# A change to a kernel

A Trainium2 kernel in Tile. Each change is traced through the code before it is run; then its result is given, and at the end why.

## The inputs

From the reference program:

~~~python
kernel_name = 'mk_adaln_ffn_d1_seqx_r4_c95fc1'
~~~

The reference program's inputs, by name, type and shape:

~~~text
x: float32 [32, 64, 1024]
itok_B_8_3872: int32 [32]
L0_cond_log_dt: float32 [64]
L0_cond_C: float32 [64, 64, 2]
L0_cond_log_A_real: float32 [64, 64]
L0_cond_A_imag: float32 [64, 64]
L0_cond_D: float32 [64]
L0_ffn_gate_qweight: int32 [128, 2752]
L0_ffn_gate_scales: float16 [8, 2752]
L0_ffn_gate_zeros: int32 [8, 344]
L0_ffn_up_qweight: int32 [128, 2752]
L0_ffn_up_scales: float16 [8, 2752]
L0_ffn_up_zeros: int32 [8, 344]
L0_ffn_down_qweight: int32 [344, 1024]
L0_ffn_down_scales: float16 [22, 1024]
L0_ffn_down_zeros: int32 [22, 128]
~~~

## The kernel

This version passes the check below.

~~~python
from contextlib import ExitStack, nullcontext
import numpy as np
import concourse.bass as bass
import concourse.tile as tile
from concourse import mybir
from concourse._compat import with_exitstack
F32 = mybir.dt.float32
F16 = mybir.dt.float16
F8 = mybir.dt.float8e4
I32 = mybir.dt.int32
I8 = mybir.dt.int8
U8 = mybir.dt.uint8
AF = mybir.ActivationFunctionType
ALU = mybir.AluOpType
SIZE = {F32: 4, I32: 4, F16: 2}
PSUM = bass.MemoryType.PSUM
DRAM = bass.MemoryType.DRAM
B, H, L, N = 32, 64, 1024, 64
INTER = 2752
GH, GI = 8, 22
NT = 43
GU_CHUNKS = [(0, 512), (512, 512), (1024, 512), (1536, 512), (2048, 512), (2560, 192)]
KSCALE = 64.0
MAGIC = 12582912.0
LOW_NIBBLES = 0x0F0F0F0F
UNPACK_SPLIT_NS, UNPACK_NIBBLE_NS = 900, 600
RATES = {"first": (0.15, 2.6), "pairs": 0.27, "late": 2.2}
LAG_LIMIT = 3000.0
LOG2E = 1.4426950408889634
LN2_HI = 0.693359375
LN2_LO = -2.12194440e-4
TWO_PI = 6.283185307179586
EXPM1 = (0.00139338, 0.00836325, 0.04166646, 0.16666577, 0.5, 1.0)
def split_bits(v, *bits):
    parts = []
    for b in bits:
        e = np.floor(np.log2(abs(v)))
        q = 2.0 ** (e - b + 1)
        p = np.floor(v / q) * q
        parts.append(float(p))
        v -= p
    return parts + [float(np.float32(v))]
C1, C2, C3 = split_bits(TWO_PI, 8, 8)
NCONST = 108
def shape_constants():
    c = np.zeros((128, NCONST), np.float32)
    c[:, 0:32] = np.arange(32)
    c[:, 32:64] = 32 * np.arange(32)
    c[:64, 64], c[64:, 64] = 0.0, -0.25
    c[:64, 65], c[64:, 65] = -0.25, 0.0
    c[:64, 66], c[64:, 66] = 2.0, -2.0
    c[:, 76] = 1.0
    c[:, 68:76] = np.arange(128)[:, None] + 128 * np.arange(8)[None, :]
    return c
def head_coefficients(nc, side, co, temp, prm, sgn, h0, nh):
    t = lambda n=1: temp([128, n, nh], F32) if n > 1 else temp([128, nh], F32)
    ts, tt, stt = nc.vector.tensor_scalar, nc.vector.tensor_tensor, nc.vector.scalar_tensor_tensor
    gt, gs = side.tensor_tensor, side.tensor_scalar
    hs = slice(h0, h0 + nh)
    wide = lambda a: a.unsqueeze(1).to_broadcast([128, 2, nh])
    def expm1_parts(x):
        n = x.shape[1] if len(x.shape) == 3 else 1
        k, r, q, p2 = t(n), t(n), t(n), t(n)
        ts(k, x, LOG2E, MAGIC, ALU.mult, ALU.add)
        ts(k, k, -MAGIC, None, ALU.add)
        stt(r, k, -LN2_HI, x, ALU.mult, ALU.add)
        stt(r, k, -LN2_LO, r, ALU.mult, ALU.add)
        ts(p2.bitcast(I32), k, 127.0, 8388608.0, ALU.add, ALU.mult)
        ts(q, r, EXPM1[0], None, ALU.mult)
        for c in EXPM1[1:]:
            stt(q, q, c, r, ALU.add, ALU.mult)
        return q, p2
    ex = t(2)
    ts(ex, prm[:, 0:2, hs], -87.0, 88.0, ALU.max, ALU.min)
    q, p2 = expm1_parts(ex)
    stt(ex, q, 1.0, p2, ALU.add, ALU.mult)
    ea, dt = ex[:, 0], ex[:, 1]
    aim, c2 = prm[:, 2, hs], prm[:, 3:5, hs]
    na, wh, wl = (co[k][:, hs] for k in ("na", "wh", "wl"))
    w, m = t(), t()
    stt(na, ea, -1.0, dt, ALU.mult, ALU.mult)
    tt(w, aim, dt, ALU.mult)
    yield
    ts(wh, w, 1.0 / TWO_PI, MAGIC / 8192.0, ALU.mult, ALU.add)
    ts(wh, wh, -MAGIC / 8192.0, None, ALU.add)
    stt(wl, wh, -C1, w, ALU.mult, ALU.add)
    stt(wl, wh, -C2, wl, ALU.mult, ALU.add)
    stt(wl, wh, -C3, wl, ALU.mult, ALU.add)
    ts(m, wh, MAGIC, -MAGIC, ALU.add, ALU.add)
    tt(wh, wh, m, ALU.subtract)
    ts(wl, wl, 1.0 / TWO_PI, None, ALU.mult)
    fr, sn, sh = t(), t(), t()
    tt(fr, wh, wl, ALU.add)
    ts(fr, fr, 0.5, -0.5, ALU.min, ALU.max)
    a2, m2, d, p, q2, wri, sd, wa, wb = t(), t(), t(), t(2), t(2), t(2), t(2), t(2), t(2)
    gt(a2, ea, ea, ALU.mult)
    gt(m2, aim, aim, ALU.mult)
    gt(d, a2, m2, ALU.add)
    gt(p, c2, wide(ea), ALU.mult)
    gt(q2, c2, wide(aim), ALU.mult)
    gt(wri[:, 0], q2[:, 1], p[:, 0], ALU.subtract)
    gt(wri[:, 1], q2[:, 0], p[:, 1], ALU.add)
    yield
    nc.scalar.activation(sh, fr, AF.Sin, scale=3.1415925)
    nc.scalar.activation(sn, fr, AF.Sin, scale=6.283185)
    nc.vector.reciprocal(d, d)
    gs(sd[:, 0], d, sgn, None, ALU.mult)
    gs(sd[:, 1], d, 2.0, None, ALU.mult)
    gt(wa, wri, sd, ALU.mult)
    gt(wb[:, 0], wri[:, 1], sd[:, 0], ALU.mult)
    gt(wb[:, 1], wri[:, 0], sd[:, 1], ALU.mult)
    x2 = t()
    ts(x2, na, -87.0, None, ALU.max)
    q, p2 = expm1_parts(x2)
    em, e = t(), t()
    tt(em, q, p2, ALU.mult)
    stt(e, q, 1.0, p2, ALU.add, ALU.mult)
    stt(em, p2, -1.0, em, ALU.add, ALU.add)
    cm, n0, n1 = t(), t(), t()
    stt(cm, sh, -2.0, sh, ALU.mult, ALU.mult)
    stt(n0, cm, 1.0, em, ALU.add, ALU.mult)
    tt(n1, e, sn, ALU.mult)
    tt(n0, n0, cm, ALU.add)
    ab = co["ab"][:, :, hs]
    tt(wa, wa, wide(n0), ALU.mult)
    tt(wb, wb, wide(n1), ALU.mult)
    tt(ab[:, 0], wa[:, 0], wb[:, 0], ALU.add)
    tt(ab[:, 1], wa[:, 1], wb[:, 1], ALU.subtract)
    yield
def decay_tables(nc, pool, co, cst, h0):
    xd = pool.tile([128, 8, 64], F32, name=f"xd{h0 // 8}", bufs=1, tag=f"xd{h0 // 8 % 4}")
    for h in range(8):
        nc.scalar.activation(xd[:, h, :], cst[:, 0:64], AF.Exp, scale=co["na"][:, h0 + h:h0 + h + 1])
    return xd
def decay_tables_wide(nc, pool, co, cst, h0, nh):
    xd = pool.tile([128, nh, 64], F32, name=f"xw{nh}")
    for h in range(0, nh, 8):
        nc.gpsimd.tensor_tensor(
            xd[:, h:h + 8], co["na"][:, h0 + h:h0 + h + 8].unsqueeze(2).to_broadcast([128, 8, 64]),
            cst[:, 0:64].unsqueeze(1).to_broadcast([128, 8, 64]), ALU.mult)
    yield
    nc.scalar.activation(xd, xd, AF.Exp)
    yield [xd[:, h:h + 8] for h in range(0, nh, 8)]
def phase_tables(nc, side, pool, co, cst, h0, nh):
    ts, tt, stt = nc.vector.tensor_scalar, nc.vector.tensor_tensor, nc.vector.scalar_tensor_tensor
    hs = slice(h0, h0 + nh)
    idx = cst[:, 0:64].unsqueeze(1).to_broadcast([128, nh, 64])
    per = lambda a, n: a[:, hs].unsqueeze(2).to_broadcast([128, nh, n])
    t = lambda name, n: pool.tile([128, nh, n], F32, name=name)
    off1, off2 = cst[:, 64:65], cst[:, 65:66]
    ph, pl = t("ph", 64), t("pl", 64)
    tt(ph, per(co["wh"], 64), idx, ALU.mult)
    side.tensor_tensor(pl, per(co["wl"], 64), idx, ALU.mult)
    r1, r2 = t("r1", 64), t("r2", 32)
    ts(r1, ph, off1, MAGIC, ALU.add, ALU.add)
    ts(r2, ph[:, :, 32:], off2, MAGIC, ALU.add, ALU.add)
    stt(r1, r1, MAGIC, ph, ALU.subtract, ALU.subtract)
    stt(r2, r2, MAGIC, ph[:, :, 32:], ALU.subtract, ALU.subtract)
    stt(r1, r1, off1, pl, ALU.subtract, ALU.subtract)
    stt(r2, r2, off2, pl[:, :, 32:], ALU.subtract, ALU.subtract)
    for r in (r1, r2):
        nc.scalar.activation(r, r, AF.Sin, scale=3.1415925)
    for r in (r1, r2):
        sq_op = nc.scalar.activation(r, r, AF.Square, scale=1.4142135623730951)
    return r1, r2, sq_op
def kernel_factors(nc, pool, co, xd, s1, s2, h0, nh):
    tt, stt = nc.vector.tensor_tensor, nc.vector.scalar_tensor_tensor
    per = lambda a: a[:, h0:h0 + nh].unsqueeze(2).to_broadcast([128, nh, 32])
    t = lambda name: pool.tile([128, 8, 32], F32, name=name, bufs=2)[:, :nh, :]
    e1, e2 = t("e1t"), t("e2t")
    stt(e2, s1[:, :, :32], 1.0, xd[:, :, :32], ALU.subtract, ALU.mult)
    stt(e1, s1[:, :, 32:], 1.0, per(co["ab"][:, 0]), ALU.subtract, ALU.mult)
    stt(s2, s2, 1.0, per(co["ab"][:, 1]), ALU.subtract, ALU.mult)
    tt(e1, e1, s2, ALU.add)
    last = tt(e1, e1, xd[:, :, 32:], ALU.mult)
    return e1, e2, last
class ScratchPool:
    def __init__(self, take):
        self.take = take
    def tile(self, shape, dtype, name):
        return self.take(shape, dtype, name)
class Core:
    def __init__(self, ctx, tc, io):
        self.tc, self.nc, self.io = tc, tc.nc, io
        pool = lambda name, **k: ctx.enter_context(tc.tile_pool(name=name, **k))
        self.keep = pool("keep", bufs=1)
        self.cv = pool("cv", bufs=2)
        self.fw = pool("fw", bufs=2)
        self.up_stack = ctx.enter_context(ExitStack())
        self.up = self.up_stack.enter_context(tc.tile_pool(name="up", bufs=2, side="right"))
        self.dram = pool("dram", bufs=1, space=DRAM)
        self.ps_a = pool("ps_a", bufs=2, space=PSUM)
        self.ps_b_stack, self.ps_b, self.ps_mode = ExitStack(), None, None
        ctx.enter_context(self.ps_b_stack)
        self.banks("single")
        self.lag = 0.0
        self.kpad = self.dram.tile([H, 2, 1152], F16, name="kpad")
        self.dm, self.known = {}, set()
        self.marks = {}
        self.sg, self.t0, self.us, self.raw = {}, {}, {}, {}
        keep = self.keep
        self.wgu = [[keep.tile([128, GH, min(w, 2688 - w0)], F8, name=f"w{which}{w0}") for w0, w in GU_CHUNKS]
                    for which in range(2)]
        self.wmix = keep.tile([128, GH, 128], F8, name="wmix")
        self.x = [[keep.tile([128, 8, 512], F16, name=f"x{k}{b}") for k in "hl"] for b in range(2)]
        self.ihl = keep.tile([128, 21, 2, 512], F16, name="ihl")
        self.ic = [keep.tile([128, 512], F16, name=f"ic{b}") for b in range(2)]
        self.spill = self.dram.tile([21, 128, 2, 512], F16, name="spill")
    def banks(self, mode):
        if self.ps_mode != mode:
            self.ps_b_stack.close()
            self.ps_b = self.ps_b_stack.enter_context(
                self.tc.tile_pool(name="ps_b_" + mode, bufs={"pair": 2, "single": 4}[mode], space=PSUM))
            self.ps_mode = mode
    def psum(self, name, place="a"):
        if place == "a":
            return self.ps_a.tile([128, 2, 512], F32, name=name, tag="a")
        shape = [128, 2, 512] if self.ps_mode == "pair" else [128, 1, 512]
        return self.ps_b.tile(shape, F32, name=name, tag="b")
    def pool_first(self, out, a, b, op):
        with self.tc.high_priority(offset=300):
            self.nc.gpsimd.tensor_tensor(out, a, b, op)
    def dve(self, ns):
        self.lag = max(-LAG_LIMIT, min(LAG_LIMIT, self.lag + ns))
    def act(self, ns):
        self.lag = max(-LAG_LIMIT, min(LAG_LIMIT, self.lag - ns))
    def scratch(self, tiles):
        spaces = [[t.rearrange("p g t -> p (g t)") if len(t.shape) == 3 else t.rearrange("p g k t -> p (g k t)"), 0]
                  for t in tiles]
        def take(shape, dt, name=None):
            n = 1
            for d in shape[1:]:
                n *= d
            size = n * SIZE[dt] // 2
            for sp in spaces:
                if sp[1] + size <= sp[0].shape[1]:
                    v = sp[0][:shape[0], sp[1]:sp[1] + size].bitcast(dt)
                    sp[1] += size
                    if len(shape) == 3:
                        v = v.rearrange("p (a b) -> p a b", b=shape[2])
                    return v
            raise ValueError(name)
        return take
    def after(self, key):
        return self.tc.issue_after(self.marks[key]) if key in self.marks else nullcontext()
    def mark(self, key, inst):
        self.marks[key] = inst.ins
    def load_params(self, take):
        nc, io = self.nc, self.io
        self.prm = take([128, 5, H], F32)
        nc.sync.dma_start(self.prm, io["prm"])
        self.cst = self.keep.tile([128, NCONST], F32, name="cst")
        nc.sync.dma_start(self.cst, io["cst"])
    def load_small(self):
        nc, io, take = self.nc, self.io, self.take
        self.lens = take([128, B], I32)
        nc.sync.dma_start(self.lens, io["lens"])
        self.sgu = take([128, NT, GH], F16)
        nc.sync.dma_start(self.sgu, io["sgu"])
        self.sdn = take([128, GH, GI], F16)
        nc.sync.dma_start(self.sdn, io["sdn"])
    def masks(self):
        nc = self.nc
        lf = self.take([128, B], F32)
        nc.vector.tensor_copy(lf, self.lens)
        self.mask = self.keep.tile([128, 8, B], F32, name="mask")
        nc.vector.tensor_tensor(
            self.mask,
            self.cst[:, 68:76].unsqueeze(2).to_broadcast([128, 8, B]),
            lf.unsqueeze(1).to_broadcast([128, 8, B]),
            ALU.is_lt,
        )
        nc.vector.tensor_scalar(self.mask, self.mask, 1.0 / KSCALE, None, ALU.mult)
    def scale_ratios(self, s16, nt, g, name, last_factor):
        nc, keep = self.nc, self.keep
        ratio = keep.tile([128, nt, g - 1], F32, name=name + "r")
        last = keep.tile([128, nt], F32, name=name + "l")
        s, z = self.take([128, nt, g], F32), self.take([128, nt, g], F32)
        nc.scalar.copy(s, s16)
        for t0, t1, p0, p1, f in last_factor:
            nc.scalar.mul(last[p0:p1, t0:t1], s[p0:p1, t0:t1, g - 1], f)
        nc.vector.tensor_scalar(z, s, 0.0, 2.0 ** -60, ALU.is_equal, ALU.mult)
        nc.vector.tensor_tensor(s, s, z, ALU.add)
        for t0 in range(0, nt, 11):
            t1 = min(nt, t0 + 11)
            nc.vector.reciprocal(z[:, t0:t1], s[:, t0:t1])
        nc.vector.tensor_tensor(ratio, s[:, :, : g - 1], z[:, :, 1:], ALU.mult)
        return ratio, last
    def make_kernel(self, pool, e1, e2, h0, nh):
        nc = self.nc
        q = self.psum("kq")[:32, 0, :32 * nh].rearrange("p (h n) -> p h n", n=32)
        nc.tensor.matmul(q, self.cst[0:1, 76:108], self.dm[h0 // 16][:, h0 % 16:h0 % 16 + nh], start=True, stop=False, skip_group_check=True)
        for h in range(nh):
            nc.tensor.matmul(q[:, h, :], e1[:, h, :], e2[:, h, :], start=False, stop=(h == nh - 1),
                             skip_group_check=True)
        kb = pool.tile([32, 2, 8, 32], F16, name="kb", bufs=2)[:, :, :nh, :]
        nc.scalar.activation(kb[:, 0], q, AF.Copy, scale=KSCALE)
        nc.vector.scalar_tensor_tensor(kb[:, 1], q, KSCALE, kb[:, 0], ALU.mult, ALU.subtract)
        for k in range(2):
            (nc.scalar if h0 < 8 else nc.sync).dma_start(
                self.kpad[h0:h0 + nh, k, 128:].rearrange("h (a b) -> a h b", b=32), kb[:, k])
        self.known.update(range(h0, h0 + nh))
    def taps(self, pool, h0):
        if h0 // 16 not in self.dm:
            dm = pool.tile([1, 16, 32], F32, name="dm") if h0 >= 32 else self.take([1, 16, 32], F32)
            self.nc.sync.dma_start(dm, self.io["dpad"][:, h0:h0 + 16, :])
            self.dm[h0 // 16] = dm
    def group(self, pool, h0, nh, xd, tables=None):
        nc, co = self.nc, self.co
        side = nc.vector
        self.taps(pool, h0)
        s1, s2, sq_op = phase_tables(nc, side, tables or pool, co, self.cst, h0, nh)
        self.mark(("sq", h0), sq_op)
        self.dve(3900)
        self.act(3000)
        yield
        e1, e2, last = kernel_factors(nc, pool, co, xd[:, h0 % 8:h0 % 8 + nh], s1, s2, h0, nh)
        self.mark(("e", h0), last)
        self.dve(2100)
        self.factors = e1, e2
        yield
        self.make_kernel(pool, e1, e2, h0, nh)
        yield
    def groups(self, pool, tables, starts):
        steps = decay_tables_wide(self.nc, tables, self.co, self.cst, starts[0], 8 * len(starts))
        next(steps)
        for _ in range(4):
            yield
        with self.after("act"):
            xds = next(steps)
        self.act(2000 * len(xds))
        yield
        for h0, xd in zip(starts, xds):
            yield from self.group(pool, h0, 8, xd)
    def conv_fetch(self, k):
        self.raw[k] = [self.take([128, 32 * B], d) for d in (F32, F16, F16)]
        self.us[k] = [r.rearrange("p (c h b) -> p c h b", h=4, b=B) for r in self.raw[k]]
        self.nc.sync.dma_start(self.raw[k][0], self.io["xF"][k])
    def conv_split(self, k, after):
        u, uh, ul = self.us[k]
        with self.after(("sq", after)):
            self.nc.scalar.copy(uh, u)
        with self.after(("e", after)):
            self.nc.vector.tensor_tensor(ul, u, uh, ALU.subtract)
        self.us[k] = uh, ul
    def conv_load(self, h0):
        nc = self.nc
        u = self.cv.tile([128, 8, 4, B], F32, name="u", bufs=1)
        nc.sync.dma_start(u.rearrange("p c h b -> p (c h b)"), self.io["xF"][h0 // 4])
        uh = self.cv.tile([128, 8, 4, B], F16, name="uh")
        ul = self.cv.tile([128, 8, 4, B], F16, name="ul")
        nc.vector.tensor_copy(uh, u)
        self.dve(600)
        self.pool_first(ul, u, uh, ALU.subtract)
        return uh, ul
    def toeplitz(self, h):
        halves = lambda t: t.rearrange("p (k l) -> p k l", k=2)
        if h < 8 or h == 15:
            j = h % 15
            t0 = halves(self.wgu[j % 2][1 + j // 2].rearrange("p g w -> p (g w)").bitcast(F16))
        elif 11 <= h < 15:
            t0 = halves(self.raw[h - 11][0].bitcast(F16))
        else:
            t0 = self.cv.tile([128, 2, L], F16, name="t0", bufs=3)
        self.nc.sync.dma_start(
            t0, bass.AP(self.kpad.tensor, self.kpad.offset + h * 2304 + 1, ap=[[1, 128], [1152, 2], [1, L]])
        )
        return t0
    def conv_head(self, hh):
        nc = self.nc
        h = hh % 16
        for k in range(hh, hh + 4):
            if k // 4 not in self.us and k // 16 == hh // 16:
                self.us[k // 4] = self.conv_load(4 * (k // 4))
        for k in range(hh, hh + (16 if hh < 16 else 3)):
            if k not in self.t0 and k // 16 == hh // 16 and k in self.known:
                self.t0[k] = self.toeplitz(k)
        uh, ul = self.us[hh // 4]
        t0 = self.t0[hh]
        if h % 2 == 0:
            self.cq = self.psum("cq", "b" if hh < 16 else "a")[:, 0].rearrange("p (c h b) -> p c h b", h=2, b=B)
        q = self.cq
        for d in range(8):
            for k, (lw, uu) in enumerate(((0, uh), (0, ul), (1, uh))):
                nc.tensor.matmul(
                    q[:, d:, h % 2, :], t0[:, lw, 128 * d:128 * d + 128], uu[:, 0:8 - d, h % 4, :],
                    start=(d == 0 and k == 0 and h % 2 == 0), stop=(d == 7 and k == 2 and h % 2 == 1),
                    skip_group_check=True,
                )
            yield
        if h % 2 == 1:
            ts = slice(32 * (h - 1), 32 * (h + 1))
            y = self.cv.tile([128, 8, 2, B], F32, name="y", bufs=2)
            yv = y.rearrange("p g h b -> p g (h b)")
            xh, xl = self.x[hh // 16 % 2]
            with self.tc.high_priority(offset=100), nullcontext():
                nc.vector.tensor_tensor(y, q, self.mask.unsqueeze(2).to_broadcast([128, 8, 2, B]), ALU.mult)
                nc.scalar.copy(xh[:, :, ts], yv)
                split = nc.vector if h == 15 else nc.gpsimd
                split.tensor_tensor(xl[:, :, ts], yv, xh[:, :, ts], ALU.subtract)
            self.dve(660)
            self.act(570)
    def conv(self, blk):
        for h in range(16):
            yield from self.conv_head(16 * blk + h)
    def unpack(self, src, zsrc, dst, rows, w):
        nc, up = self.nc, self.up
        ts = nc.vector.tensor_scalar
        p = up.tile([128, 512], I32, name="upk_p")[:rows, :w]
        nc.sync.dma_start(p, src)
        z = up.tile([128, 2, 64], I32, name="upk_z")[:rows, :, :w // 8]
        nc.sync.dma_start(z[:, 0], zsrc)
        yield
        a = up.tile([128, 2, 512], I32, name="upk_a", bufs=1)[:rows, :, :w]
        m = up.tile([128, 8, 512], F8, name="upk_m")[:rows, :, :w]
        ts(z[:, 1], z[:, 0], 4, None, ALU.logical_shift_right)
        ts(z, z, LOW_NIBBLES, -1, ALU.bitwise_and, ALU.bitwise_xor)
        ts(a[:, 0], p, LOW_NIBBLES, None, ALU.bitwise_and)
        ts(a[:, 1], p, 4, LOW_NIBBLES, ALU.logical_shift_right, ALU.bitwise_and)
        self.dve(UNPACK_SPLIT_NS * w / 512)
        yield
        minus = z.bitcast(I8)
        for j in range(8):
            q = a[:, j % 2].bitcast(U8).rearrange("p (c e b) -> p e c b", e=2, b=4)[:, :, :, j // 2]
            out = m[:, j, :].rearrange("p (c e) -> p e c", e=2)
            nc.vector.tensor_tensor(out, q, minus, ALU.add, saturate=False)
            self.dve(UNPACK_NIBBLE_NS * w / 512)
            if j % 2 == 1 and j < 7:
                yield
        nc.sync.dma_start(dst.rearrange("(r j) w -> r j w", j=8), m)
    def unpack_gu(self, which, w0, w):
        md = self.dram.tile([L, w], F8, name=f"m{which}{w0}")
        yield from self.unpack(
            self.io["qgu"][which, :, w0:w0 + w], self.io["zgu"][which, :, w0 // 8:(w0 + w) // 8], md, 128, w)
        load = lambda d, a, b: self.nc.sync.dma_start(d, md[:, a:b].rearrange("(g p) w -> p g w", p=128))
        full = min(w, 2688 - w0)
        load(self.wgu[which][w0 // 512], 0, full)
        if full < w:
            load(self.wmix[:, :, 64 * which:64 * which + 64], full, w)
    def unpack_dn(self, i, w0, w):
        rows = (128, 128, 88)[i]
        md = self.dram.tile([rows * 8, w], F8, name=f"md{i}_{w0}")
        yield from self.unpack(
            self.io["qdn"][128 * i:128 * i + rows, w0:w0 + w],
            self.io["zdn"][128 * i:128 * i + rows, w0 // 8:(w0 + w) // 8], md, rows, w)
        ng = rows * 8 // 128
        wd = self.wd[i][w0 // 512]
        self.nc.sync.dma_start(wd[:, 0:ng], md[:ng * 128, :].rearrange("(g p) w -> p g w", p=128))
        if i == 2:
            for half in range(2):
                self.nc.sync.dma_start(wd[64 * half:64 * half + 64, 5], md[640:704, :])
    def rescale(self, q, col, n=1):
        if self.lag <= 0:
            self.dve(130 + 535 * n)
            self.nc.vector.tensor_scalar(q, q, col, None, ALU.mult)
        else:
            self.act(220 + 370 * n)
            self.mark("act", self.nc.scalar.activation(q, q, AF.Copy, scale=col))
    def products(self, i, b, v):
        nc = self.nc
        if b == 0:
            hl = self.ihl[:, i]
        else:
            hl = self.fw.tile([128, 2, 512], F16, name="spill", bufs=1)
        nc.scalar.copy(hl[:, 0], v)
        self.act(520)
        self.pool_first(hl[:, 1], v, hl[:, 0], ALU.subtract)
        if b == 1:
            nc.sync.dma_start(self.spill[i], hl)
    def gu_one(self, ct, b, place):
        nc = self.nc
        q = self.psum("chq", place)[:, 0]
        cols = slice(128 * (ct % 21), 128 * (ct % 21) + 128)
        xh, xl = self.x[b]
        for g in range(GH):
            lw = self.wgu[ct // 21][0][:, g, cols]
            nc.tensor.matmul(q, lw, xh[:, g, :], start=(g == 0), stop=False, skip_group_check=True)
            nc.tensor.matmul(q, lw, xl[:, g, :], start=False, stop=(g == GH - 1), skip_group_check=True)
            if g < GH - 1:
                self.rescale(q, self.rgu[:, ct, g:g + 1])
                yield
        last = self.lgu[:, ct:ct + 1]
        if ct < 21:
            sg = self.fw.tile([128, 2, 512], F32, name="sg", tag="sg", bufs=2)[:, 0]
            nc.scalar.activation(sg, q, AF.Silu, scale=last)
            self.act(580)
            self.sg[ct] = sg
        else:
            v = self.fw.tile([128, 2, 512], F32, name="v", bufs=1)[:, 0]
            nc.vector.scalar_tensor_tensor(v, q, last, self.sg.pop(ct - 21), ALU.mult, ALU.mult)
            self.dve(660)
            self.products(ct - 21, b, v)
        yield
    def gu_pair(self, ct, place):
        nc = self.nc
        q = self.psum("chq", place)
        cols = slice(128 * (ct % 21 % 4), 128 * (ct % 21 % 4) + 128)
        for g in range(GH):
            lw = self.wmix[:, g] if ct == 42 else self.wgu[ct // 21][ct % 21 // 4][:, g, cols]
            for b, (xh, xl) in enumerate(self.x):
                nc.tensor.matmul(q[:, b], lw, xh[:, g, :], start=(g == 0), stop=False, skip_group_check=True)
                nc.tensor.matmul(q[:, b], lw, xl[:, g, :], start=False, stop=(g == GH - 1), skip_group_check=True)
            if g < GH - 1:
                self.rescale(q, self.rgu[:, ct, g:g + 1], 2)
                yield
        last = self.lgu[:, ct:ct + 1]
        if ct < 21:
            sg = self.fw.tile([128, 2, 512], F32, name="sg", tag="sg", bufs=2)
            nc.scalar.activation(sg, q, AF.Silu, scale=last)
            self.act(1000)
            self.sg[ct] = sg
        elif ct < 42:
            v = self.fw.tile([128, 2, 512], F32, name="v", bufs=1)
            nc.vector.scalar_tensor_tensor(v, q, last, self.sg.pop(ct - 21), ALU.mult, ALU.mult)
            self.dve(1200)
            for b in range(2):
                self.products(ct - 21, b, v[:, b])
        else:
            sg = self.fw.tile([128, 2, 512], F32, name="sg", tag="sg", bufs=2)
            v = self.fw.tile([128, 2, 512], F32, name="v", bufs=1)
            lo, hi = slice(0, 64), slice(64, 128)
            nc.scalar.activation(sg[hi], q[lo], AF.Silu, scale=last[lo])
            nc.vector.scalar_tensor_tensor(v[hi], q[hi], last[hi], sg[hi], ALU.mult, ALU.mult)
            for b, ic in enumerate(self.ic):
                nc.scalar.copy(ic[hi], v[hi, b])
                nc.vector.tensor_tensor(ic[lo], v[hi, b], ic[hi], ALU.subtract)
        yield
    def dn_chain(self, nt, blk, place):
        nc = self.nc
        q = self.psum("chq", place)[:, 0]
        for g in range(GI):
            lw = self.wd[g // 8][nt // 4][:, g % 8, 128 * (nt % 4):128 * (nt % 4) + 128]
            if g < 21:
                nc.tensor.matmul(q, lw, self.ihl[:, g, 0], start=(g == 0), stop=False, skip_group_check=True)
                nc.tensor.matmul(q, lw, self.ihl[:, g, 1], start=False, stop=False, skip_group_check=True)
                self.rescale(q, self.rdn[:, nt, g:g + 1])
                if nt == 7 and blk % 2 == 0:
                    nc.sync.dma_start(self.ihl[:, g], self.spill[g])
                yield
            else:
                nc.tensor.matmul(q, lw, self.ic[blk % 2], start=False, stop=True, skip_group_check=True)
        rows, cols = slice(128 * nt, 128 * nt + 128), slice(512 * blk, 512 * blk + 512)
        if blk == 3:
            xr = self.res[nt // 2]
        elif nt % 2 == 0:
            xr = self.xr = self.residual(self.fw, nt, blk)
        else:
            xr = self.xr
        xr = xr[:, nt % 2]
        o = self.fw.tile([128, 512], F16, name="o", bufs=3)
        self.act(580)
        for part in ((slice(0, 256), slice(256, 512)) if (blk, nt) == (3, 7) else (slice(0, 512),)):
            nc.scalar.activation(o[:, part], q[:, part], AF.Copy, scale=self.ldn[:, nt:nt + 1])
            (nc.gpsimd if blk < 3 else nc.vector).tensor_tensor(xr[:, part], xr[:, part], o[:, part], ALU.add)
        nc.sync.dma_start(self.io["out"][rows, cols], xr)
        yield
    def residual(self, pool, n0, blk):
        rows, cols = slice(128 * n0, 128 * n0 + 256), slice(512 * blk, 512 * blk + 512)
        xr = pool([128, 2, 512], F32) if callable(pool) else pool.tile([128, 2, 512], F32, name="xr", tag="sg", bufs=2)
        self.nc.sync.dma_start(
            xr, self.io["xT"].rearrange("l h b -> l (h b)")[rows, cols].rearrange("(k p) t -> p k t", p=128))
        return xr
def roll(c, items, sides):
    items, active = list(items), []
    used = {"a": 0, "b": 0}
    stage, credit = 0, {}
    def place(kind, wide):
        full = {"pair": 2, "single": 4}[kind]
        if used["b"] == 0:
            c.banks(kind)
        if c.ps_mode == kind and used["b"] < full and (kind == "single" or used["a"] == 2):
            return "b"
        if used["a"] < 2 and (kind == "pair" or wide or c.ps_mode == "pair"):
            return "a"
        return None
    def begin():
        nonlocal stage
        if not items:
            return None
        s, kind, wide, make = items[0]
        if s != stage:
            for side, _, must in sides.get(stage, ()):
                for _ in side if must else ():
                    pass
        where = place(kind, wide)
        if where is None:
            return None
        items.pop(0)
        stage = s
        used[where] += 1
        active.append((s, make(where), where))
        return active[-1]
    while items or active:
        begin()
        for a in list(active):
            try:
                next(a[1])
            except StopIteration:
                active.remove(a)
                used[a[2]] -= 1
                new = begin()
                if new:
                    next(new[1])
            if any(o[0] < stage for o in active):
                continue
            for side, rate, _ in sides.get(stage, ()):
                credit[side] = credit.get(side, 0.0) + rate
                while credit[side] >= 1:
                    credit[side] -= 1
                    next(side, None)
@with_exitstack
def tile_ssm_ffn(ctx, tc, io):
    nc = tc.nc
    c = Core(ctx, tc, io)
    keep = c.keep
    def drain(gens):
        for u, ahead in zip(gens, gens[2:] + [None, None]):
            for n, _ in enumerate(u):
                if n == 1 and ahead is not None:
                    next(ahead)
                yield
    unpacks = ([c.unpack_gu(which, w0, w) for w0, w in GU_CHUNKS for which in range(2)]
               + [c.unpack_dn(i, w0, 512) for w0 in (0, 512) for i in range(3)])
    unpack_it = drain(unpacks)
    c.take = c.scratch([c.ihl])
    kg_stack = ExitStack()
    kg = kg_stack.enter_context(tc.tile_pool(name="kg", bufs=1))
    take = c.scratch(c.x[1])
    c.load_params(take)
    zero = take([H, 2, 128], F16)
    nc.gpsimd.memset(zero, 0.0)
    warm = take([128, 1], F32)
    nc.vector.memset(warm, 0.0)
    nc.scalar.activation(warm, warm, AF.Exp)
    co = c.co = {k: keep.tile([128, H], F32, name=k) for k in ("wh", "wl", "na")}
    co["ab"] = keep.tile([128, 2, H], F32, name="ab")
    steps = head_coefficients(nc, nc.vector, co, take, c.prm, c.cst[:, 66:67], 0, 32)
    next(steps)
    c.taps(kg, 0)
    c.load_small()
    for k in range(2):
        c.conv_fetch(k)
    nc.sync.dma_start(c.kpad[:, :, 0:128], zero)
    next(unpacks[0])
    next(unpacks[1])
    for k in range(2, 4):
        c.conv_fetch(k)
    c.taps(kg, 16)
    xd = [decay_tables(nc, kg, co, c.cst, h0) for h0 in (0, 8)]
    next(steps)
    next(steps)
    tables = ScratchPool(take)
    def busy(n):
        e1, e2 = (e.rearrange("p h n -> p (h n)") for e in c.factors)
        for _ in range(n):
            nc.tensor.matmul(c.psum("wq")[:, 0, :128], e1, e2, start=True, stop=True)
    g8 = c.group(kg, 8, 8, xd[1])
    for k, h0 in enumerate((0, 4)):
        for _ in c.group(kg, h0, 4, xd[0], tables):
            pass
        for h in range(h0, h0 + 4):
            c.t0[h] = c.toeplitz(h)
        busy(8 - 4 * k)
        c.conv_split(k, h0)
    next(g8)
    next(g8)
    c.masks()
    with c.after(("sq", 8)):
        xd += [decay_tables(nc, kg, co, c.cst, h0) for h0 in (16, 24)]
    tc.no_sync_barrier()
    g16, g24 = (c.group(kg, h0, 8, xd[h0 // 8]) for h0 in (16, 24))
    def ratios_gu():
        c.rgu, c.lgu = c.scale_ratios(c.sgu, NT, GH, "gu", [
            (0, 21, 0, 128, 1.0), (21, 42, 0, 128, 0.0625), (42, 43, 0, 64, 1.0), (42, 43, 64, 128, 0.0625)])
    def ratios_dn():
        c.rdn, c.ldn = c.scale_ratios(c.sdn, GH, GI, "dn", [(0, 8, 0, 128, 16.0)])
    def kernel_8():
        next(g8)
        for k in (2, 3):
            c.conv_split(k, 8)
    events = {15: kernel_8, 56: ratios_gu, 100: lambda: next(g16), 108: lambda: next(g16), 116: lambda: next(g24), 120: ratios_dn}
    for i, _ in enumerate(c.conv(0)):
        if i in events:
            events[i]()
        if i % 8 == 0 and 16 <= i <= 96:
            next(unpack_it)
    def second():
        next(g24)
        c.us[4] = c.conv_load(16)
        for _ in range(6):
            yield
        next(g16)
        for h in range(16, 19):
            c.t0[h] = c.toeplitz(h)
        for _ in range(14):
            yield
        next(g24)
        kg_stack.close()
        wdp = ctx.enter_context(tc.tile_pool(name="wdp", bufs=1))
        c.wd = [[wdp.tile([128, (8, 8, 6)[i], 512], F8, name=f"wd{i}{half}") for half in range(2)] for i in range(3)]
        for _ in range(10):
            yield
        yield from c.conv(1)
    def slowly(gen):
        for _ in gen:
            for _ in range(4):
                yield
    def late():
        c.up_stack.close()
        with tc.tile_pool(name="kg2", bufs=1, side="right") as kg2:
            take = c.scratch(c.x[0])
            c.prm = take([128, 5, H], F32)
            nc.sync.dma_start(c.prm, io["prm"])
            yield from slowly(head_coefficients(nc, nc.vector, co, take, c.prm, c.cst[:, 66:67], 32, 32))
            yield from slowly(c.groups(kg2, ScratchPool(take), (32, 40, 48, 56)))
        for blk in (2, 3):
            yield from c.conv(blk)
    def residuals():
        take = c.scratch(c.x[0])
        c.res = [c.residual(take, n0, 3) for n0 in (0, 2, 4, 6)]
        yield
    late_it = late()
    sides = {
        0: [(unpack_it, RATES["first"][0], False), (second(), RATES["first"][1], True)],
        1: [(unpack_it, RATES["first"][0], False)],
        2: [(unpack_it, RATES["pairs"], True)],
        3: [(late_it, RATES["late"], False)],
        4: [(late_it, RATES["late"], True)],
        6: [(residuals(), 1.0, True)],
    }
    def one(s, b):
        return [(s, "single", s == 1, lambda where, ct=ct: c.gu_one(ct, b, where)) for i in range(4) for ct in (i, 21 + i)]
    def pairs(s, i0):
        order = [ct for i in range(i0, 21) for ct in (i, 21 + i)] + [42]
        return [(s, "pair", True, lambda where, ct=ct: c.gu_pair(ct, where)) for ct in order]
    def down(s, blk):
        return [(s, "single", blk > 1, lambda where, nt=nt: c.dn_chain(nt, blk, where)) for nt in range(8)]
    items = one(0, 0) + one(1, 1) + pairs(2, 4) + down(3, 0) + down(4, 1) + pairs(5, 0) + down(6, 2) + down(7, 3)
    c.lag = 0.0
    roll(c, items, sides)
def layout(x, itok_B_8_3872, L0_cond_log_dt, L0_cond_C, L0_cond_log_A_real, L0_cond_A_imag, L0_cond_D,
           L0_ffn_gate_qweight, L0_ffn_gate_scales, L0_ffn_gate_zeros, L0_ffn_up_qweight, L0_ffn_up_scales,
           L0_ffn_up_zeros, L0_ffn_down_qweight, L0_ffn_down_scales, L0_ffn_down_zeros):
    A = np.asarray
    xt = A(x).transpose(2, 1, 0)
    C = A(L0_cond_C)
    log_dt = np.broadcast_to(A(L0_cond_log_dt)[None, :], (N, H))
    prm = np.stack([A(L0_cond_log_A_real).T, log_dt, A(L0_cond_A_imag).T, C[:, :, 0].T, C[:, :, 1].T], 1)
    dpad = np.zeros((1, H, 32), np.float32)
    dpad[0, :, 0] = A(L0_cond_D)
    gs, us, ds = A(L0_ffn_gate_scales), A(L0_ffn_up_scales), A(L0_ffn_down_scales)
    cols = np.concatenate([gs[:, :2688], us[:, :2688], gs[:, 2688:], us[:, 2688:]], 1)
    zgu = np.stack([A(L0_ffn_gate_zeros), A(L0_ffn_up_zeros)], 0)
    io = {
        "xT": xt,
        "xF": xt.reshape(8, 128, 16, 4 * B)[:, ::-1].transpose(2, 1, 0, 3).reshape(16, 128, 32 * B),
        "prm": np.concatenate([prm, prm], 0),
        "cst": shape_constants(),
        "dpad": dpad,
        "lens": np.broadcast_to(A(itok_B_8_3872)[None, :], (128, B)),
        "sgu": cols.reshape(GH, NT, 128).transpose(2, 1, 0),
        "sdn": ds.reshape(GI, 8, 128).transpose(2, 1, 0),
        "zgu": np.repeat(zgu, 16, 1),
        "zdn": np.repeat(A(L0_ffn_down_zeros), 16, 0),
        "qgu": np.stack([A(L0_ffn_gate_qweight), A(L0_ffn_up_qweight)], 0),
        "qdn": A(L0_ffn_down_qweight),
    }
    return {k: np.ascontiguousarray(v) for k, v in io.items()}
def kernel(**inputs):
    import concourse.bacc as bacc
    from concourse.bass_utils import run_bass_kernel_spmd
    arrays = layout(**inputs)
    nc = bacc.Bacc("TRN2", target_bir_lowering=False, num_devices=1)
    io = {k: nc.dram_tensor(k, v.shape, mybir.dt.from_np(v.dtype), kind="ExternalInput").ap()
          for k, v in arrays.items()}
    io["out"] = nc.dram_tensor("out", (L, H * B), F32, kind="ExternalOutput").ap()
    with tile.TileContext(nc) as tc:
        tile_ssm_ffn(tc, io)
    r = run_bass_kernel_spmd(nc, [arrays], core_ids=[0])
    out = r.results[0]["out"].reshape(L, H, B)
    return np.ascontiguousarray(out.transpose(2, 1, 0))
~~~

## The check

Each version is built for the chip and then run in the instruction-level simulator with its race detector on. The run must end, and the outputs must be finite and agree with the reference within bounds. A version can fail by a data race, a semaphore race, a deadlock, NaN or inf, wrong values, a read of memory that it has not written, or a refusal by the build. The simulator fills memory that was never written with NaN and refuses most reads of bytes that still belong to an earlier tile. Tile gives a tile its slot at its first write; tiles of one tag take their slots in the order in which the code first writes them, while other ready work may be reordered; a deadlock over slots is found when the kernel is built.

## Change 1, to the kernel above

~~~diff
--- before.py
+++ after.py
@@ -21,11 +21,12 @@
 NT = 43
 GU_CHUNKS = [(0, 512), (512, 512), (1024, 512), (1536, 512), (2048, 512), (2560, 192)]
 KSCALE = 64.0
+PLACES = {("a", "pair"): 1, ("a", "single"): 2, ("b", "pair"): 3, ("b", "single"): 6}
 MAGIC = 12582912.0
 LOW_NIBBLES = 0x0F0F0F0F
 UNPACK_SPLIT_NS, UNPACK_NIBBLE_NS = 900, 600
-RATES = {"first": (0.15, 2.6), "pairs": 0.27, "late": 2.2}
-LAG_LIMIT = 3000.0
+RATES = {"first": (0.06, 2.6), "second": 0.14, "pairs": 0.25, "late": 1.35}
+LAG_LIMIT = 6000.0
 LOG2E = 1.4426950408889634
 LN2_HI = 0.693359375
 LN2_LO = -2.12194440e-4
@@ -189,13 +190,13 @@
         self.up_stack = ctx.enter_context(ExitStack())
         self.up = self.up_stack.enter_context(tc.tile_pool(name="up", bufs=2, side="right"))
         self.dram = pool("dram", bufs=1, space=DRAM)
-        self.ps_a = pool("ps_a", bufs=2, space=PSUM)
-        self.ps_b_stack, self.ps_b, self.ps_mode = ExitStack(), None, None
-        ctx.enter_context(self.ps_b_stack)
-        self.banks("single")
+        self.ps, self.ps_stack, self.ps_mode = {}, {}, {}
+        for place in "ba":
+            self.ps_stack[place] = ctx.enter_context(ExitStack())
+            self.banks(place, "single")
         self.lag = 0.0
         self.kpad = self.dram.tile([H, 2, 1152], F16, name="kpad")
-        self.dm, self.known = {}, set()
+        self.dm, self.known, self.ready = {}, set(), set()
         self.marks = {}
         self.sg, self.t0, self.us, self.raw = {}, {}, {}, {}
         keep = self.keep
@@ -206,17 +207,19 @@
         self.ihl = keep.tile([128, 21, 2, 512], F16, name="ihl")
         self.ic = [keep.tile([128, 512], F16, name=f"ic{b}") for b in range(2)]
         self.spill = self.dram.tile([21, 128, 2, 512], F16, name="spill")
-    def banks(self, mode):
-        if self.ps_mode != mode:
-            self.ps_b_stack.close()
-            self.ps_b = self.ps_b_stack.enter_context(
-                self.tc.tile_pool(name="ps_b_" + mode, bufs={"pair": 2, "single": 4}[mode], space=PSUM))
-            self.ps_mode = mode
+    def banks(self, place, mode):
+        if self.ps_mode.get(place) != mode:
+            self.ps_stack[place].close()
+            self.ps[place] = self.ps_stack[place].enter_context(self.tc.tile_pool(
+                name=f"ps_{place}_{mode}", bufs=PLACES[place, mode], space=PSUM,
+                side="left" if place == "a" else "right"))
+            self.ps_mode[place] = mode
+    def need(self, *keys):
+        while not self.ready.issuperset(keys):
+            next(self.unpacking)
     def psum(self, name, place="a"):
-        if place == "a":
-            return self.ps_a.tile([128, 2, 512], F32, name=name, tag="a")
-        shape = [128, 2, 512] if self.ps_mode == "pair" else [128, 1, 512]
-        return self.ps_b.tile(shape, F32, name=name, tag="b")
+        shape = [128, 2 if self.ps_mode[place] == "pair" else 1, 512]
+        return self.ps[place].tile(shape, F32, name=name, tag=place)
     def pool_first(self, out, a, b, op):
         with self.tc.high_priority(offset=300):
             self.nc.gpsimd.tensor_tensor(out, a, b, op)
@@ -309,12 +312,14 @@
         nc, co = self.nc, self.co
         side = nc.vector
         self.taps(pool, h0)
-        s1, s2, sq_op = phase_tables(nc, side, tables or pool, co, self.cst, h0, nh)
+        with self.after("dve" if h0 >= 32 else ("y", 15)):
+            s1, s2, sq_op = phase_tables(nc, side, tables or pool, co, self.cst, h0, nh)
         self.mark(("sq", h0), sq_op)
         self.dve(3900)
         self.act(3000)
         yield
-        e1, e2, last = kernel_factors(nc, pool, co, xd[:, h0 % 8:h0 % 8 + nh], s1, s2, h0, nh)
+        with self.after("dve" if h0 >= 32 else None):
+            e1, e2, last = kernel_factors(nc, pool, co, xd[:, h0 % 8:h0 % 8 + nh], s1, s2, h0, nh)
         self.mark(("e", h0), last)
         self.dve(2100)
         self.factors = e1, e2
@@ -349,9 +354,10 @@
         nc.sync.dma_start(u.rearrange("p c h b -> p (c h b)"), self.io["xF"][h0 // 4])
         uh = self.cv.tile([128, 8, 4, B], F16, name="uh")
         ul = self.cv.tile([128, 8, 4, B], F16, name="ul")
-        nc.vector.tensor_copy(uh, u)
-        self.dve(600)
-        self.pool_first(ul, u, uh, ALU.subtract)
+        nc.scalar.copy(uh, u)
+        self.act(1000)
+        nc.vector.tensor_tensor(ul, u, uh, ALU.subtract)
+        self.dve(1200)
         return uh, ul
     def toeplitz(self, h):
         halves = lambda t: t.rearrange("p (k l) -> p k l", k=2)
@@ -394,7 +400,8 @@
             yv = y.rearrange("p g h b -> p g (h b)")
             xh, xl = self.x[hh // 16 % 2]
             with self.tc.high_priority(offset=100), nullcontext():
-                nc.vector.tensor_tensor(y, q, self.mask.unsqueeze(2).to_broadcast([128, 8, 2, B]), ALU.mult)
+                self.mark(("y", hh), nc.vector.tensor_tensor(
+                    y, q, self.mask.unsqueeze(2).to_broadcast([128, 8, 2, B]), ALU.mult))
                 nc.scalar.copy(xh[:, :, ts], yv)
                 split = nc.vector if h == 15 else nc.gpsimd
                 split.tensor_tensor(xl[:, :, ts], yv, xh[:, :, ts], ALU.subtract)
@@ -413,17 +420,19 @@
         yield
         a = up.tile([128, 2, 512], I32, name="upk_a", bufs=1)[:rows, :, :w]
         m = up.tile([128, 8, 512], F8, name="upk_m")[:rows, :, :w]
-        ts(z[:, 1], z[:, 0], 4, None, ALU.logical_shift_right)
-        ts(z, z, LOW_NIBBLES, -1, ALU.bitwise_and, ALU.bitwise_xor)
-        ts(a[:, 0], p, LOW_NIBBLES, None, ALU.bitwise_and)
-        ts(a[:, 1], p, 4, LOW_NIBBLES, ALU.logical_shift_right, ALU.bitwise_and)
+        with self.after("dve"):
+            ts(z[:, 1], z[:, 0], 4, None, ALU.logical_shift_right)
+            ts(z, z, LOW_NIBBLES, -1, ALU.bitwise_and, ALU.bitwise_xor)
+            ts(a[:, 0], p, LOW_NIBBLES, None, ALU.bitwise_and)
+            ts(a[:, 1], p, 4, LOW_NIBBLES, ALU.logical_shift_right, ALU.bitwise_and)
         self.dve(UNPACK_SPLIT_NS * w / 512)
         yield
         minus = z.bitcast(I8)
         for j in range(8):
             q = a[:, j % 2].bitcast(U8).rearrange("p (c e b) -> p e c b", e=2, b=4)[:, :, :, j // 2]
             out = m[:, j, :].rearrange("p (c e) -> p e c", e=2)
-            nc.vector.tensor_tensor(out, q, minus, ALU.add, saturate=False)
+            with self.after("dve"):
+                nc.vector.tensor_tensor(out, q, minus, ALU.add, saturate=False)
             self.dve(UNPACK_NIBBLE_NS * w / 512)
             if j % 2 == 1 and j < 7:
                 yield
@@ -435,6 +444,7 @@
         load = lambda d, a, b: self.nc.sync.dma_start(d, md[:, a:b].rearrange("(g p) w -> p g w", p=128))
         full = min(w, 2688 - w0)
         load(self.wgu[which][w0 // 512], 0, full)
+        self.ready.add((which, w0 // 512))
         if full < w:
             load(self.wmix[:, :, 64 * which:64 * which + 64], full, w)
     def unpack_dn(self, i, w0, w):
@@ -445,6 +455,7 @@
             self.io["zdn"][128 * i:128 * i + rows, w0 // 8:(w0 + w) // 8], md, rows, w)
         ng = rows * 8 // 128
         wd = self.wd[i][w0 // 512]
+        self.ready.add(("dn", i, w0 // 512))
         self.nc.sync.dma_start(wd[:, 0:ng], md[:ng * 128, :].rearrange("(g p) w -> p g w", p=128))
         if i == 2:
             for half in range(2):
@@ -452,7 +463,7 @@
     def rescale(self, q, col, n=1):
         if self.lag <= 0:
             self.dve(130 + 535 * n)
-            self.nc.vector.tensor_scalar(q, q, col, None, ALU.mult)
+            self.mark("dve", self.nc.vector.tensor_scalar(q, q, col, None, ALU.mult))
         else:
             self.act(220 + 370 * n)
             self.mark("act", self.nc.scalar.activation(q, q, AF.Copy, scale=col))
@@ -493,6 +504,7 @@
         yield
     def gu_pair(self, ct, place):
         nc = self.nc
+        self.need(*((k, ct % 21 // 4 if ct < 42 else 5) for k in ((ct // 21,) if ct < 42 else (0, 1))))
         q = self.psum("chq", place)
         cols = slice(128 * (ct % 21 % 4), 128 * (ct % 21 % 4) + 128)
         for g in range(GH):
@@ -527,6 +539,7 @@
         yield
     def dn_chain(self, nt, blk, place):
         nc = self.nc
+        self.need(*(("dn", i, nt // 4) for i in range(3)))
         q = self.psum("chq", place)[:, 0]
         for g in range(GI):
             lw = self.wd[g // 8][nt // 4][:, g % 8, 128 * (nt % 4):128 * (nt % 4) + 128]
@@ -560,33 +573,28 @@
         self.nc.sync.dma_start(
             xr, self.io["xT"].rearrange("l h b -> l (h b)")[rows, cols].rearrange("(k p) t -> p k t", p=128))
         return xr
-def roll(c, items, sides):
+def roll(c, items, sides, spare):
     items, active = list(items), []
     used = {"a": 0, "b": 0}
     stage, credit = 0, {}
-    def place(kind, wide):
-        full = {"pair": 2, "single": 4}[kind]
-        if used["b"] == 0:
-            c.banks(kind)
-        if c.ps_mode == kind and used["b"] < full and (kind == "single" or used["a"] == 2):
-            return "b"
-        if used["a"] < 2 and (kind == "pair" or wide or c.ps_mode == "pair"):
-            return "a"
-        return None
+    def place(s, kind):
+        for where in "ba":
+            room = PLACES[where, kind] if kind == "pair" or where == "b" else spare[s]
+            if used[where] == 0 and room:
+                c.banks(where, kind)
+            if c.ps_mode[where] == kind and used[where] < room:
+                return where
     def begin():
         nonlocal stage
-        if not items:
+        where = place(*items[0][:2]) if items else None
+        if where is None:
             return None
-        s, kind, wide, make = items[0]
+        s, kind, make = items.pop(0)
         if s != stage:
             for side, _, must in sides.get(stage, ()):
                 for _ in side if must else ():
                     pass
-        where = place(kind, wide)
-        if where is None:
-            return None
-        items.pop(0)
-        stage = s
+            stage = s
         used[where] += 1
         active.append((s, make(where), where))
         return active[-1]
@@ -603,6 +611,8 @@
                     next(new[1])
             if any(o[0] < stage for o in active):
                 continue
+            if stage in sides and c.ps_mode["a"] == "pair" and used["a"] == 0 and stage in (3, 4):
+                c.banks("a", "single")
             for side, rate, _ in sides.get(stage, ()):
                 credit[side] = credit.get(side, 0.0) + rate
                 while credit[side] >= 1:
@@ -621,7 +631,7 @@
                 yield
     unpacks = ([c.unpack_gu(which, w0, w) for w0, w in GU_CHUNKS for which in range(2)]
                + [c.unpack_dn(i, w0, 512) for w0 in (0, 512) for i in range(3)])
-    unpack_it = drain(unpacks)
+    unpack_it = c.unpacking = drain(unpacks)
     c.take = c.scratch([c.ihl])
     kg_stack = ExitStack()
     kg = kg_stack.enter_context(tc.tile_pool(name="kg", bufs=1))
@@ -678,12 +688,15 @@
         next(g8)
         for k in (2, 3):
             c.conv_split(k, 8)
-    events = {15: kernel_8, 56: ratios_gu, 100: lambda: next(g16), 108: lambda: next(g16), 116: lambda: next(g24), 120: ratios_dn}
+    events = {7: kernel_8, 56: ratios_gu, 72: ratios_dn}
     for i, _ in enumerate(c.conv(0)):
         if i in events:
             events[i]()
         if i % 8 == 0 and 16 <= i <= 96:
             next(unpack_it)
+    next(g16)
+    next(g16)
+    next(g24)
     def second():
         next(g24)
         c.us[4] = c.conv_load(16)
@@ -703,9 +716,10 @@
         yield from c.conv(1)
     def slowly(gen):
         for _ in gen:
-            for _ in range(4):
+            for _ in range(7):
                 yield
     def late():
+        c.need(*(("dn", i, k) for i in range(3) for k in range(2)))
         c.up_stack.close()
         with tc.tile_pool(name="kg2", bufs=1, side="right") as kg2:
             take = c.scratch(c.x[0])
@@ -722,22 +736,23 @@
     late_it = late()
     sides = {
         0: [(unpack_it, RATES["first"][0], False), (second(), RATES["first"][1], True)],
-        1: [(unpack_it, RATES["first"][0], False)],
-        2: [(unpack_it, RATES["pairs"], True)],
+        1: [(unpack_it, RATES["second"], False)],
+        2: [(unpack_it, RATES["pairs"], False)],
         3: [(late_it, RATES["late"], False)],
         4: [(late_it, RATES["late"], True)],
         6: [(residuals(), 1.0, True)],
     }
+    spare = {0: 0, 1: 2, 3: 1, 4: 0, 6: 2, 7: 2}
     def one(s, b):
-        return [(s, "single", s == 1, lambda where, ct=ct: c.gu_one(ct, b, where)) for i in range(4) for ct in (i, 21 + i)]
+        return [(s, "single", lambda where, ct=ct: c.gu_one(ct, b, where)) for i in range(4) for ct in (i, 21 + i)]
     def pairs(s, i0):
         order = [ct for i in range(i0, 21) for ct in (i, 21 + i)] + [42]
-        return [(s, "pair", True, lambda where, ct=ct: c.gu_pair(ct, where)) for ct in order]
+        return [(s, "pair", lambda where, ct=ct: c.gu_pair(ct, where)) for ct in order]
     def down(s, blk):
-        return [(s, "single", blk > 1, lambda where, nt=nt: c.dn_chain(nt, blk, where)) for nt in range(8)]
+        return [(s, "single", lambda where, nt=nt: c.dn_chain(nt, blk, where)) for nt in range(8)]
     items = one(0, 0) + one(1, 1) + pairs(2, 4) + down(3, 0) + down(4, 1) + pairs(5, 0) + down(6, 2) + down(7, 3)
     c.lag = 0.0
-    roll(c, items, sides)
+    roll(c, items, sides, spare)
 def layout(x, itok_B_8_3872, L0_cond_log_dt, L0_cond_C, L0_cond_log_A_real, L0_cond_A_imag, L0_cond_D,
            L0_ffn_gate_qweight, L0_ffn_gate_scales, L0_ffn_gate_zeros, L0_ffn_up_qweight, L0_ffn_up_scales,
            L0_ffn_up_zeros, L0_ffn_down_qweight, L0_ffn_down_scales, L0_ffn_down_zeros):
~~~

### Trace

1. Hunks in order.
- `PLACES` gives tiles per PSUM place and mode; `RATES` and `LAG_LIMIT` change pacing.
- `Core` opens PSUM pools "b" (right) and "a" (left), both switchable; `need`, `ready` and `psum` are new or rewritten.
- `group` gains NoSync edges to "dve" or ("y", 15).
- `conv_load` moves its copy to Scalar and its subtract to Vector.
- The mask multiply and Vector rescale are marked; unpack arithmetic follows "dve".
- `ready.add` is called in both unpackers; `gu_pair`, `dn_chain` and `late` call `need`.
- `roll` has a new `place`, and `place` now precedes the draining of "must" sides.
- Events move to 7, 56 and 72; g16 and g24 steps move after `conv(0)`.
- `slowly` yields 7 times; stage 2's unpacking is no longer "must"; `spare` is added.

2. PSUM space. Singles: a has 2 tiles of one bank, b has 6, together 8 banks. Pairs: a has 1 tile of two banks, b has 3, together 8. Mixed modes still give a two banks and b six. A [128,1,512] fp32 tile is exactly 2 KiB. `kq` takes 256 columns of index 0 and `wq` takes 128. These fit.

3. Does event 7 overwrite a live Toeplitz table? The yield i=7 follows head 0's d=7 matmuls. `kernel_8` makes heads 8..15 known, and head 1 then issues `toeplitz(8..15)`. Head 15 reuses `wgu[0][1]`, which held `t0[0]`, whose readers are all already issued. Heads 11..14 reuse `raw[0..3][0]`, whose `conv_split` reads were issued earlier (k=2,3 in the same event). Tile orders the rewrites after those reads.

4. Scratch in `ihl`. In 2-byte units: dm0 1024, lens 64, sgu 344, sdn 176, raws 4×4096, dm1 1024, lf 64, ratios 1376 and 704. The sum is 21160 of 21504. dm1 starts at 17992, inside slice 17; stage 0 products write slices 0..3 only, so g16 and g24 still find it intact. `sdn` is read at event 72, before any product.

5. NoSync edges. ("y", 15) is absent for groups 0, 4 and 8, so `after` gives `nullcontext`; for g16 it exists, since `conv(0)` has ended. "dve" always names an instruction traced earlier. Every edge points backwards in code, and no earlier target needs the later work, so no cycle is formed. `after(None)` finds no key.

6. New operands. `nc.scalar.copy(uh, u)` writes SBUF fp16; the Vector subtract reads two full-height SBUF tiles. Both are legal, and both tiles start at partition 0, so no cross-quadrant input pair arises.

7. Can `need` raise StopIteration? The key ("dn", 2, 1) is added in the same segment that ends `drain`, so a `need` that itself drives that segment would fail inside a generator. Count: 18 unpackers × 4 yields, so advance 73 ends it. `conv(0)` gives 11. Stage 0 makes about 45 credit calls at 0.06 and stage 1 about 16 at 0.14: 4 more, so 15. `need` for ct=25 raises this to 17. Stage 2 has 35 chains at about 8 calls each. By the time the last one starts, about 250 calls at 0.25 give 62, total 79. The sides, using `next(side, None)`, therefore exhaust it before stage 3. Chunk 5 of up needs advance 49, long passed. The keys match in form: (which, 0..5) and ("dn", i, 0..1).

8. First chunk. `gu_one` has no `need` and reads chunk 0, ready at advance 9 of the 11 made in `conv(0)`. `c.wd` is set in `second()`, which is drained before the first stage 1 chain runs.

9. Slots in stages 3 and 4. A pair chain leaves a, then `place(3, "single")` finds b still in pair mode and takes a's one spare slot. Sides stay blocked while stage 2 chains live, so, until the drain on leaving stage 4, `kq` and `cq` appear only with a single. One chain plus one `cq` is two tiles in two slots. The Tile scheduler takes slots from a free pool, so successive `cq` tiles reuse the free slot. Stage 4 has spare 0, so a belongs to `late`.

10. The 4 to 5 change. Question: is `late` still inside a convolution when a changes mode? Its steps: 3×7 + 17×7 + 256 = 396. A `dn_chain` takes 23 advances. Numbering passes, C1 starts in a at 92, C2..C7 in b at 99..104, C8 in a at 114, and D1 sets stage 4 at 121. Stage 3 gives about 139 calls, or 188 steps. Sides stop until C8 ends at 136, then about 50 calls add 68. D8 starts at 144 with `late` near step 256, which is step 116 of two convolution blocks, with `cq` of heads 14 and 15 open.

11. At pass 145 `begin` calls `place(5, "pair")`: b is busy in single mode, `used["a"] == 0`, and room is 1, so `banks("a", "pair")` closes the single pool. Only then does `for _ in side if must` run the remaining 140 steps. The open `cq` thus gets its last matmuls and its mask read after its pool was closed. The old code drained first.

12. Do bytes collide? During the drain, the code first finishes the old `cq` and its `y` read, and only then asks the pair pool for the next `cq`; `make(where)` comes after the whole drain. So every access to the old tile precedes, in code, the first write over its bank. A release that depends on all accessors covers the late ones, giving a one-slot chain without a cycle. The later `cq` tiles are [128,2,512] and use `[:, 0]`, which is valid. The printed lines do not show whether the builder rejects a tile whose pool is closed; the Trainium skill does not say.

13. `late` closes `up_stack` after its `need`. All unpackers have ended by then (step 7), so no `up` tile is used later. In stage 6 to 7 the place a remains single, and `residuals` uses only SBUF scratch in `x[0]` after the pairs.

14. Weighing. No certain fault of values, order or space follows from the lines. The riskiest access is the open `cq` used past its pool's close; it is closed by the drain preceding `active.append((s, make(where), where))`, which keeps the order of accesses intact. A refusal or a lifetime error there is the chief remaining risk. The forecast is a pass, with modest confidence.

Verdict before the run: it passes the check (chance of passing: 60 in 100).

### Result

The version passed the check. It also gave the right result on a Trainium2 chip.

## Why change 1 passed

A near version produced NaN or inf:

~~~text
NonfiniteError: the PE array's copy of I-1953's weights has 150 nan elements, 0.91552734375%
~~~

From that version to this one:

~~~diff
--- before.py
+++ after.py
@@ -197,5 +197,5 @@
         self.lag = 0.0
         self.kpad = self.dram.tile([H, 2, 1152], F16, name="kpad")
-        self.dm, self.known = {}, set()
+        self.dm, self.known, self.ready = {}, set(), set()
         self.marks = {}
         self.sg, self.t0, self.us, self.raw = {}, {}, {}, {}
@@ -215,4 +215,7 @@
                 side="left" if place == "a" else "right"))
             self.ps_mode[place] = mode
+    def need(self, *keys):
+        while not self.ready.issuperset(keys):
+            next(self.unpacking)
     def psum(self, name, place="a"):
         shape = [128, 2 if self.ps_mode[place] == "pair" else 1, 512]
@@ -442,4 +445,5 @@
         full = min(w, 2688 - w0)
         load(self.wgu[which][w0 // 512], 0, full)
+        self.ready.add((which, w0 // 512))
         if full < w:
             load(self.wmix[:, :, 64 * which:64 * which + 64], full, w)
@@ -452,4 +456,5 @@
         ng = rows * 8 // 128
         wd = self.wd[i][w0 // 512]
+        self.ready.add(("dn", i, w0 // 512))
         self.nc.sync.dma_start(wd[:, 0:ng], md[:ng * 128, :].rearrange("(g p) w -> p g w", p=128))
         if i == 2:
@@ -500,4 +505,5 @@
     def gu_pair(self, ct, place):
         nc = self.nc
+        self.need(*((k, ct % 21 // 4 if ct < 42 else 5) for k in ((ct // 21,) if ct < 42 else (0, 1))))
         q = self.psum("chq", place)
         cols = slice(128 * (ct % 21 % 4), 128 * (ct % 21 % 4) + 128)
@@ -534,4 +540,5 @@
     def dn_chain(self, nt, blk, place):
         nc = self.nc
+        self.need(*(("dn", i, nt // 4) for i in range(3)))
         q = self.psum("chq", place)[:, 0]
         for g in range(GI):
@@ -625,5 +632,5 @@
     unpacks = ([c.unpack_gu(which, w0, w) for w0, w in GU_CHUNKS for which in range(2)]
                + [c.unpack_dn(i, w0, 512) for w0 in (0, 512) for i in range(3)])
-    unpack_it = drain(unpacks)
+    unpack_it = c.unpacking = drain(unpacks)
     c.take = c.scratch([c.ihl])
     kg_stack = ExitStack()
@@ -713,4 +720,5 @@
                 yield
     def late():
+        c.need(*(("dn", i, k) for i in range(3) for k in range(2)))
         c.up_stack.close()
         with tc.tile_pool(name="kg2", bufs=1, side="right") as kg2:
@@ -730,5 +738,5 @@
         0: [(unpack_it, RATES["first"][0], False), (second(), RATES["first"][1], True)],
         1: [(unpack_it, RATES["second"], False)],
-        2: [(unpack_it, RATES["pairs"], True)],
+        2: [(unpack_it, RATES["pairs"], False)],
         3: [(late_it, RATES["late"], False)],
         4: [(late_it, RATES["late"], True)],
~~~

The easiest place to break is a pair chain traced before its weight chunk has been loaded. By recount, 11 unpack advances come from `conv(0)`. Stages 0 and 1 add 45 calls at 0.06 and 16 at 0.14, so 4 more. The chain for `ct` 25 is therefore built at advance 15, but `load(self.wgu[1][1])` comes in advance 17. In `gu_pair`, `self.need(...)` steps `self.unpacking` until `self.ready.add((which, w0 // 512))` has run, which follows the load, and only then traces the matmuls.

The near version lacks these lines. Its drain of the unpacking came only on leaving stage 2, after the pair chains had started. The bytes were not blank: `toeplitz` stores head 1's fp16 table in `wgu[1][1]`. Read as fp8, some of those bytes are NaN, which fits the message: 150 of 16384 weights is 0.91552734375%, where a wholly unwritten tile would be all NaN. The message names no tile, so `wgu[1][1]` is likely, not shown.

The rule comes from the code: dependencies follow the order in which the program traces accesses, so a read traced before its load gets no wait on it. The passing kernel before the change was protected by faster pacing, 0.15 in stages 0 and 1 and 0.27 in stage 2; its exact margin was not run.

The trace in hindsight. The forecast was right. Step 7 decided it with "`need` for ct=25 raises this to 17", which is the line that matters, but steps 10 to 12 and 14 then treated the closing of a PSUM pool as the main risk. Its counts, "stage 1 about 16 at 0.14" and "so 15", hold on recount: the sides stop counting once the first pair chain makes `stage` 2, and they stay blocked until the chain for `ct` 25 has been traced. Step 12 rested on unseen builder behaviour. The pass shows that the build accepts this program, which settles the doubt about the closed pool as far as such a case arises. The pass also agrees with step 7 that `need` never exhausts the generator.

To carry over. When the pacing of a generator that loads weights is slowed, count its advances up to each consumer and check that a line forces the load to be traced before the read, above all where the weight tile earlier held other data.
